# A change to a kernel

A Trainium2 kernel in raw Bass. Each change is traced through the code before it is run; then its result is given, and at the end why.

## The inputs

From the reference program:

~~~python
kernel_name = 'mk_gnn_preln_d4_gnn_r8_3448a7'
~~~

The reference program's inputs, by name, type and shape:

~~~text
x: float32 [12500, 16]
src: int32 [412500]
dst: int32 [412500]
edge_attr_16: float32 [412500, 16]
edge_attr_6: float32 [412500, 6]
edge_attr_8: float32 [412500, 8]
edge_type_90: int32 [412500]
edge_weight: float32 [412500]
node_vec1: float32 [12500, 1]
L0_gnn_weight: float32 [16]
L0_gnn_self_loop_weight: float32 []
L1_gnn_W_msg_tp: float32 [16, 8, 16]
L1_gnn_W_msg_lin: float32 [16, 16]
L1_gnn_W_upd_tp: float32 [16, 16, 16]
L1_gnn_W_upd_lin: float32 [16, 16]
L2_gnn_Ws: float32 [16, 16]
L2_gnn_Wa: float32 [1, 48]
L2_gnn_weight: float32 [30, 16, 16]
L2_gnn_w_comp: float32 [90, 30]
L3_gnn_kW1: float32 [6, 128]
L3_gnn_kb1: float32 [128]
L3_gnn_kW2: float32 [128, 128]
L3_gnn_kb2: float32 [128]
L3_gnn_kW3: float32 [128, 256]
L3_gnn_kb3: float32 [256]
L3_gnn_root_W: float32 [4, 16, 16]
L3_gnn_root_b: float32 [4, 16]
~~~

## The kernel

This version passes the check below. Parts that the changes do not touch are left out, as marked.

~~~python
from contextlib import ExitStack, contextmanager
import numpy as np
import concourse.bass as bass
from concourse import mybir
F32 = mybir.dt.float32
I32 = mybir.dt.int32
BF16 = mybir.dt.bfloat16
F16 = mybir.dt.float16
ALU = mybir.AluOpType
ACT = mybir.ActivationFunctionType
AX = mybir.AxisListType.X
P = 128
N = 12500
E = 412500
D = 16
NQ = -(-N // P)
NP_ = P * NQ
C = 16
G = 4
GROUPS = C // G
HALVES = 2
T = -(-E // (P * C * HALVES)) * C * HALVES
EP = P * T
TURNS = T // (C * HALVES)
DD = D * D
CHUNKS = T // C
CE = C * P
GE = G * P
RELS = 90
BASES = 30
KDIM = 128
# ... lines 32 to 47 left out
    def __init__(self, eng, sem, base=0):
        self.eng, self.sem, self.base, self.n = eng, sem, base, 0
# ... lines 50 to 62 left out
def blockwise(b):
    places = min(8, NQ - 8 * b)
    return b * 128, places, places * D
# ... lines 66 to 68 left out
def build(nc, a, out):
    with ExitStack() as ctx:
        def sb(name, shape, dt=F32, where=ctx):
            return where.enter_context(nc.sbuf_tensor(unique(nc, name), shape, dt))
        def ps(name, shape, where, dt=F32):
            return where.enter_context(nc.psum_tensor(unique(nc, name), shape, dt))
        def dram(name, shape, dt=F32):
            return nc.dram_tensor(name, shape, dt).ap()
        table16 = dram("table16", (NP_, D))
        table32 = dram("table32", (NP_, 2 * D))
        sums16 = dram("sums16", (EP + P, D))
        sums32 = dram("sums32", (EP + P, 2 * D))
        scattered = dram("scattered", (NP_, D))
        added = [dram(f"added{y}", (NP_ + P, D)) for y in range(ADDED)]
        place_row = dram("place_row", (EP + 2 * CE,), F16)
# ... lines 84 to 90 stand in the diff
        tmp = sb("tmp", [P, NQ * D])
        rows = sb("rows", [P, NQ * 2 * D])
        x3, h3, tmp3 = (v[:, :].rearrange("p (q f) -> p q f", f=D) for v in (x, h, tmp))
        rows3 = rows[:, :].rearrange("p (q f) -> p q f", f=2 * D)
        stat = sb("stat", [P, 4, NQ])
        cont = sb("cont", [P, T])
        contz = sb("contz", [P, T])
        joins = sb("joins", [P, P])
        unsorted = sb("unsorted", [P, 1], I32)
# ... lines 100 to 107 stand in the diff
        iota_col = sb("iota_col", [P, 1])
        iota_place = sb("iota_place", [P, RANGE], F16)
        iota_b = sb("iota_b", [P, P], BF16)
# ... lines 111 to 117 left out
        wtp = sb("wtp", [EDGE8, DD])
        wrel = sb("wrel", [RELS, PIECES, DD], BF16)
        wvec = sb("wvec", [P, 3 * D])
        k1 = sb("k1", [EDIM, KDIM])
        k2 = sb("k2", [KDIM, KDIM])
        k3 = sb("k3", [KDIM, DD])
        b1 = sb("b1", [KDIM, 1])
        b2 = sb("b2", [KDIM, 1])
        root_b = sb("root_b", [P, DEPTH, D])
        bd_lin = sb("bd_lin", [P, P])
        bd_out = sb("bd_out", [P, P])
# ... lines 129 to 134 stand in the diff
        source_rows(nc, a, SB)
        relation_weights(nc, a, SB)
        layernorm(nc, SB)
        store_table(nc, h, table16)
        edge_pass(nc, a, SB, "weighted", table16)
        node_slots(nc, SB)
        collect(nc, SB, sums16, D)
        sum_unsorted(nc, a, SB, sums16, D)
        node_update_0(nc, SB)
        layernorm(nc, SB)
# ... lines 145 to 150 stand in the diff
        store_table(nc, rows, table32)
        edge_pass(nc, a, SB, "relational", table32)
        collect(nc, SB, sums32, 2 * D)
# ... lines 154 to 156 left out
        for depth in range(DEPTH):
            kernel_rows(nc, SB, depth)
            store_table(nc, rows, table32)
            edge_pass(nc, a, SB, "kernel_kept" if depth else "kernel_net", table32)
# ... lines 161 to 164 left out
def constants(nc, a, SB):
    g = SB.get
    x, tmp = g("x"), g("tmp")
    loads = [
# ... lines 169 to 178 left out
        (g("k3")[:, :], a["w_k3"]),
        (g("b1")[:, :], a["L3_gnn_kb1"].unsqueeze(1)),
        (g("b2")[:, :], a["L3_gnn_kb2"].unsqueeze(1)),
# ... lines 182 to 194 left out
    with ExitStack() as ctx:
# ... lines 196 to 241 left out
def destinations(nc, a, SB):
    cont, contz, joins = SB["cont"], SB["contz"], SB["joins"]
    with ExitStack() as ctx:
        ti = ctx.enter_context(nc.sbuf_tensor(unique(nc, "ends_i32"), [P, T], I32))
        tmp = ctx.enter_context(nc.sbuf_tensor(unique(nc, "ends_tmp"), [P, T], F32))
        tf = ctx.enter_context(nc.sbuf_tensor(unique(nc, "ends_f32"), [P, T], F32))
# ... lines 248 to 253 left out
        with phase(nc, "loaded", "diag_made", "row_made", "falls_made", "total_made", "dve_step") as (
# ... lines 255 to 265 left out
            def _(dve):
# ... lines 267 to 271 left out
                c.step(dve.tensor_tensor(cont[:, 1:T], tf[:, 1:T], tf[:, 0:T - 1], ALU.is_equal))
# ... lines 273 to 277 left out
                dve.tensor_copy(small[:, 0:1], tf[:, T - 1:T]).then_inc(diag_made, 1)
                c.step(dve.tensor_scalar(SB["srange"][:, :], tf[:, :], tf[:, 0:1], None, ALU.is_equal))
                c.step(dve.tensor_reduce(small[:, 1:2], SB["srange"][:, :], AX, ALU.add))
                c.step(dve.scalar_tensor_tensor(out=small[:, 2:3], in0=SB["iota_col"][:, :], scalar=float(T),
# ... lines 282 to 287 left out
                c.step(dve.tensor_tensor(SB["srange"][:, 1:T], tf[:, 1:T], tf[:, 0:T - 1], ALU.is_lt))
                c.step(dve.tensor_reduce(small[:, 4:5], SB["srange"][:, 1:T], AX, ALU.add))
# ... lines 290 to 298 left out
                split_index(dve, c, tf[:, :], NQ, SB["srange"][:, :], SB["splace"][:, :], ti[:, :], tmp[:, :])
def source_places(nc, a, SB):
    with ExitStack() as ctx:
        ti = ctx.enter_context(nc.sbuf_tensor(unique(nc, "starts_i32"), [P, T], I32))
        tf = ctx.enter_context(nc.sbuf_tensor(unique(nc, "starts_f32"), [P, T], F32))
        tmp = ctx.enter_context(nc.sbuf_tensor(unique(nc, "starts_tmp"), [P, T], F32))
        with phase(nc, "loaded", "dve_step") as (block, loaded, dve_step):
# ... lines 306 to 309 left out
            def _(dve):
# ... lines 311 to 313 left out
                split_index(dve, c, tf[:, :], RANGE, SB["srange"][:, :], SB["splace"][:, :], ti[:, :], tmp[:, :])
def source_rows(nc, a, SB):
    with ExitStack() as ctx:
        def sb(name, shape, dt):
            return ctx.enter_context(nc.sbuf_tensor(unique(nc, name), shape, dt))
        ti, tf = sb("rows_i", [P, T], I32), sb("rows_t", [P, T], F32)
        key, own = sb("rows_key", [P, T], F32), sb("rows_own", [P, T], F32)
        place16, range16 = sb("place16", [P, T], F16), sb("range16", [P, T], F16)
        types_i, types16 = sb("types_i", [P, T], I32), sb("types16", [P, T], F16)
        with phase(nc, "loaded", "types_in", "types_made", "made", "stored", "dve_step") as (block, loaded, types_in, types_made, made, stored, dve_step):
            @block.sync
            def _(sp):
# ... lines 326 to 330 left out
                for row, v in ((SB["place_row"], place16), (SB["range_row"], range16)):
                    sp.dma_start(row[0:EP].rearrange("(p t) -> p t", p=P), v[:, :]).then_inc(stored, 16)
                    sp.dma_start(row[EP:EP + 2 * CE].rearrange("(p t) -> p t", p=P), v[:, 0:2 * C]).then_inc(stored, 16)
# ... lines 334 to 344 left out
def table_parts(nc, table, parts):
    v = table.rearrange("(o r) f -> r o f", o=OWNERS)[:, :, 0:D]
    with ExitStack() as ctx:
# ... lines 348 to 364 left out
def relation_weights(nc, a, SB):
    with ExitStack() as ctx:
# ... lines 367 to 373 left out
        p_rel = ctx.enter_context(nc.psum_tensor(unique(nc, "p_rel"), [RELS, DD], F32))
# ... lines 375 to 449 left out
def turns(eng, body):
    body(0, True)
    with eng.Fori(1, TURNS) as i:
        body(i, False)
def gather_chunk(pool, dst, width, table, idx, done, tiles=C):
    for j in range(tiles):
        pool.indirect_dma_start(
            out=dst[:, j * width:(j + 1) * width], out_offset=None, in_=table,
            in_offset=bass.IndirectOffsetOnAxis(ap=idx[:, j:j + 1], axis=0)).then_inc(done, 16)
# ... lines 459 to 465 stand in the diff
    XE = X * P
    copies = kind != "kernel_net"
    sums = SB["sums32"] if F == 32 else SB["sums16"]
# ... lines 469 to 471 left out
    with ExitStack() as ctx:
        def sb(name, shape, dt=F32):
            return ctx.enter_context(nc.sbuf_tensor(unique(nc, name), shape, dt))
        def ps(name, shape):
            return ctx.enter_context(nc.psum_tensor(unique(nc, name), shape, F32))
# ... lines 477 to 482 left out
        if X:
# ... lines 484 to 489 left out
            in_row = [ps(f"in_row{k}", [P, 512])[:, 0:X * FW] for k in range(HALVES)]
            table_parts(nc, table, tparts)
        if kind == "weighted":
            attr = sb("attr", [P, HALVES, C])
            hist = ps("hist", [P, 512])[:, 0:NQ]
            ohp = sb("ohp", [P, HALVES, C, P], BF16)
# ... lines 496 to 501 stand in the diff
            onehot = sb("onehot", [RELS, HALVES, CE], BF16)
            attr = sb("attr", [P, HALVES, C * D])
            eprod = sb("eprod", [P, C * D])
            esum = sb("esum", [P, C])
            emix = sb("emix", [P, C])
        if kind == "kernel_net":
            attr = sb("attr", [EDIM, HALVES, CE])
# ... lines 509 to 527 stand in the diff
                def load(i, b, first=False):
                    k = i * HALVES + b
                    if not first:
# ... lines 531 to 539 stand in the diff
                    if kind == "relational":
                        sp.dma_start(attr[:, b, :], a["edge_attr_16"][:, bass.ts(k, C * D)]).then_inc(attr_in[b], 16)
                        sp.dma_start(types[:, b, :], SB["type_row"][bass.ts(k, CE)].partition_broadcast(RELS)).then_inc(attr_in[b], 16)
# ... lines 543 to 549 stand in the diff
                        if not (first and b == 0):
                            sp.wait_ge(S["picked_made"], k)
                        load_ranges(k + 1, 1 - b)
                def load_places(k, b):
                    sp.dma_start(place_b[:, b, :], SB["place_row"][bass.ds(k * CE + J0 * P, XE)].partition_broadcast(P)).then_inc(place_in[b], 16)
                def load_ranges(k, b):
                    sp.dma_start(range_b[:, b, :], SB["range_row"][bass.ds(k * CE + J0 * P, XE)].partition_broadcast(P)).then_inc(range_in[b], 16)
                def store(i, b):
                    k = i * HALVES + b
                    sp.wait_ge(out_made, k + 1)
                    sp.dma_start(sums_v[:, bass.ts(k, C * F)], outb[:, b, :, :].rearrange("p j f -> p (j f)")).then_inc(stored[b], 16)
                if X:
# ... lines 562 to 566 left out
                with sp.Fori(1, TURNS) as i:
# ... lines 568 to 570 left out
                for b in range(HALVES):
                    store(TURNS - 1, b)
                for b in range(HALVES):
                    sp.wait_ge(stored[b], 16 * TURNS)
# ... lines 575 to 585 left out
            def _(pe):
# ... lines 587 to 596 left out
                def in_row_sums(k, b):
                    pe.wait_ge(S["picked_made"], k + 1)
                    for j in range(X):
# ... lines 600 to 610 left out
                if X:
# ... lines 612 to 614 left out
                if kind == "weighted":
                    pe.matmul(hist[:, :], SB["zero_b"][:, 0:P], SB["zero_b"][:, 0:NQ], start=True, stop=False, skip_group_check=True)
                    with pe.Fori(0, TURNS) as i:
# ... lines 618 to 621 left out
                            for j in range(C):
                                mm = pe.matmul(hist[:, :], ohp[:, b, j, :], ohq[:, b, j, :], start=False, stop=False, skip_group_check=True)
                            mm.then_inc(S["hot_used"], 1)
# ... lines 625 to 631 stand in the diff
                                           start=(m == 0), stop=(m == len(moving_parts) - 1))
                    mm.then_inc(w_made, 1)
                if kind == "relational":
                    with pe.Fori(0, TURNS) as i:
                        for b in range(HALVES):
                            pe.wait_ge(S["hot_made"], i * HALVES + b + 1)
                            for g in range(GROUPS):
                                matrices(i * HALVES * GROUPS + b * GROUPS + g, g % 2, onehot[:, b, g * GE:(g + 1) * GE],
                                         [SB["wrel"][:, m, :] for m in range(PIECES)])
                                around(i * HALVES + b, b, g)
                    close_sums()
                    return
# ... lines 644 to 652 stand in the diff
                def layer1(i, n):
                    b, g = divmod(n, GROUPS)
                    if g == 0:
                        pe.wait_ge(attr_in[b], (i + 1) * 16)
                    pe.wait_ge(S["h1_ready"], i * 8 + n + 1)
                    mm = pe.matmul(h1p[n % 2][:, :], SB["k1"][:, :], attr[:, b, g * GE:(g + 1) * GE], start=True, stop=True)
                    mm.then_inc(S["h1_made"], 1)
                def layer2(i, n):
                    pe.wait_ge(S["h1_ready"], i * 8 + n + 3)
                    pe.wait_ge(S["h2_ready"], i * 8 + n + 1)
# ... lines 663 to 669 stand in the diff
                    layer1(i, 1)
                    layer2(i, 0)
                    for n in range(last):
# ... lines 673 to 678 left out
            def _(act):
                if kind == "kernel_net":
                    def gelu1(i, n):
# ... lines 682 to 709 stand in the diff
                    return
                def spread_mask(k, b, first):
                    if not first:
                        act.wait_ge(S["scanned"], k - 1)
                    act.activation(mask[:, b, :, :], bcast(contz[:, bass.ts(k, C)], 1, F), ACT.Copy).then_inc(S["mask_made"], 1)
                def turn_out(k, b, i, first):
                    act.wait_ge(S["scanned"], k + 1)
                    if not first:
                        act.wait_ge(stored[b], i * 16)
                    act.activation(outb[:, b, :, :].rearrange("p j f -> p f j"), run[:, b, :, :], ACT.Copy).then_inc(out_made, 1)
# ... lines 720 to 723 left out
                with act.Fori(1, TURNS - 1) as i:
                    for b in range(HALVES):
                        spread_mask(i * HALVES + b + 1, 1 - b, False)
                        turn_out(i * HALVES + b, b, i, False)
                spread_mask(CHUNKS - 1, 1, False)
                for b in range(HALVES):
# ... lines 730 to 742 stand in the diff
                    if not first:
                        dve.wait_ge(w_made, i * 8 + (4 * b - 4))
                    dve.tensor_scalar(onehot[:, b, :], types[:, b, :], SB["iota_col"][0:RELS, 0:1], None, ALU.is_equal).then_inc(S["hot_made"], 1)
                def hot_places(i, b, first):
# ... lines 747 to 749 left out
                    for j in range(C):
                        t = bass.ds(k * C + j, 1)
                        dve.tensor_scalar(ohp[:, b, j, :], SB["iota_b"][:, :], SB["srange"][:, t], None, ALU.is_equal)
                        ins = dve.tensor_scalar(ohq[:, b, j, :], SB["iota_b"][:, 0:NQ], SB["splace"][:, t], None, ALU.is_equal)
# ... lines 754 to 770 left out
                def chunk(i, b, c, first):
                    k = i * HALVES + b
                    rows_v = got[:, b, :].rearrange("p (j f) -> p j f", f=W)
                    if kind == "weighted":
# ... lines 775 to 779 left out
                        dve.wait_ge(attr_in[b], (i + 1) * 16)
# ... lines 781 to 783 left out
                    else:
                        if kind == "kernel_net":
                            c.step(dve.tensor_copy(mask[:, b, :, :], bcast(contz[:, bass.ts(k, C)], 1, F)))
                        if X:
                            hot_rows(k + 2, b, 0, i + 1)
                        if kind == "relational":
                            dve.wait_ge(attr_in[b], (i + 1) * 32)
                            av = attr[:, b, :].rearrange("p (j f) -> p j f", f=D)
                            c.step(dve.tensor_tensor(eprod[:, :].rearrange("p (j f) -> p j f", f=D), av, bcast(SB["wvec"][:, D:2 * D], 1, C), ALU.mult))
                            c.step(dve.tensor_reduce(esum[:, :], eprod[:, :].rearrange("p (j f) -> p j f", f=D), AX, ALU.add))
# ... lines 794 to 803 stand in the diff
                            c.step(dve.tensor_reduce(
                                msg[:, b, 0:D, g * G:(g + 1) * G].rearrange("p o j -> p j o"),
                                prod[:, g % 2, :].rearrange("p (j o i) -> p j o i", j=G, o=D), AX, ALU.add))
                        product(0)
                        for g in range(1, GROUPS):
                            if X:
                                hot_rows(k + 2, b, g, i + 1)
                                if g == GROUPS - 1:
# ... lines 812 to 814 left out
                            if kind == "relational" and b == 0 and g == 2:
                                hot_relations(i, 1, first)
                        if kind == "relational":
                            c.step(dve.tensor_tensor(emix[:, :], esum[:, :], rows_v[:, :, D:D + 1].rearrange("p j f -> p (j f)"), ALU.add))
                        reduce(GROUPS - 1)
                    if kind in ("kernel_net", "kernel_kept"):
                        c.step(dve.tensor_tensor(msg[:, b, :, :], msg[:, b, :, :], rows_v[:, :, D:2 * D].rearrange("p j f -> p f j"), ALU.add))
                    if kind == "relational":
                        dve.sem_inc(got_used[b], 1)
                        c.step(dve.tensor_tensor(msg[:, b, D:2 * D, :], msg[:, b, 0:D, :], bcast(emix[:, :], 1, D), ALU.mult))
                    if kind in ("kernel_net", "kernel_kept"):
                        dve.sem_inc(got_used[b], 1)
                    if kind != "weighted":
                        dve.sem_inc(attr_used[b], 1)
                    c.step(dve.scalar_tensor_tensor(
                        out=msg[:, b, :, 0:1].rearrange("p f j -> p (f j)"), in0=run[:, 1 - b, :, C - 1:C].rearrange("p f j -> p (f j)"),
                        scalar=cont[:, bass.ds(k * C, 1)], in1=msg[:, b, :, 0:1].rearrange("p f j -> p (f j)"), op0=ALU.mult, op1=ALU.add))
                    if copies:
                        dve.wait_ge(S["mask_made"], k + 1)
# ... lines 834 to 838 left out
                    if copies:
                        dve.sem_inc(S["scanned"], 1)
# ... lines 841 to 844 left out
                    if X:
                        pick(k + 1, 1 - b, i + b)
                per_chunk = {"weighted": 4, "relational": 11, "kernel_net": 8, "kernel_kept": 8}[kind]
                def turn(i, first):
                    if kind == "relational":
# ... lines 850 to 854 left out
                if X:
# ... lines 856 to 861 left out
                if kind == "weighted":
                    dve.wait_ge(S["hot_used"], TURNS * HALVES)
                    dve.tensor_copy(SB["inv_deg"][:, :], hist[:, :])
def node_slots(nc, SB):
    deg, node_at, stat = SB["inv_deg"], SB["node_at"], SB["stat"]
    incl, has, t2 = stat[:, 0, :], stat[:, 1, :], stat[:, 2, :]
    with ExitStack() as ctx:
        ones = ctx.enter_context(nc.sbuf_tensor(unique(nc, "slot_ones"), [P, NQ], F32))
        off = ctx.enter_context(nc.psum_tensor(unique(nc, "slot_off"), [P, 1], F32))
        with phase(nc, "scanned", "offset", "dve_step") as (block, scanned, offset, dve_step):
            @block.tensor
            def _(pe):
                pe.wait_ge(scanned, 1)
                pe.matmul(off[:, :], SB["upper"][:, :], incl[:, NQ - 1:NQ], start=True, stop=True).then_inc(offset, 1)
            @block.vector
            def _(dve):
                c = Chain(dve, dve_step)
                c.step(dve.memset(ones[:, :], 1.0))
                dve.tensor_tensor_scan(incl, ones[:, :], deg[:, :], 0.0, ALU.mult, ALU.add).then_inc(scanned, 1)
# ... lines 881 to 888 left out
def collect(nc, SB, sums, F):
    agg = SB["agg"]
    with ExitStack() as ctx:
        fixed = ctx.enter_context(nc.sbuf_tensor(unique(nc, "fixed"), [P, F], F32))
        carry = ctx.enter_context(nc.psum_tensor(unique(nc, "carry"), [P, F], F32))
        with phase(nc, "carried", "fix_in", "fix_made", "fix_out", "all_in") as (block, carried, fix_in, fix_made, fix_out, all_in):
# ... lines 895 to 903 left out
            def _(pool):
                at = bass.IndirectOffsetOnAxis(ap=SB["fix_at"][:, 0:1], axis=0)
# ... lines 906 to 909 left out
                for q in range(NQ):
                    pool.indirect_dma_start(
                        out=agg[:, q * F:(q + 1) * F], out_offset=None, in_=sums,
                        in_offset=bass.IndirectOffsetOnAxis(ap=SB["node_at"][:, q:q + 1], axis=0)).then_inc(all_in, 16)
# ... lines 914 to 926 left out
def edge_pass_scatter(nc, a, SB, table):
    SPLITS = 3
    clear_added(nc, SB)
    with ExitStack() as late:
        result = SB["rows"][:, 0:RANGE]
        ctx = late.enter_context(ExitStack())
        def sb(name, shape, dt=F32):
            return ctx.enter_context(nc.sbuf_tensor(unique(nc, name), shape, dt))
        idx = sb("idx", [P, HALVES, C], I32)
        attr = sb("attr", [EDGE8, HALVES, CE])
        got = sb("got", [P, HALVES, C * D])
        prod = sb("prod", [P, 2, G * DD])
# ... lines 939 to 947 left out
        before = sb("before", [P, ADDED, P], BF16)
# ... lines 949 to 954 left out
        names = ["idx_in0", "idx_in1", "attr_in0", "attr_in1", "got_in0", "got_in1", "got_used0", "got_used1",
                 "w_made", "w_used", "msg_made", "silu_made", "spread_made", "spread_used", "hot_made", "hot_used",
                 "dve_step", "turn_open", "src_in0", "src_in1", "lower_made", "same_summed", "rows_made", "added"]
        with ExitStack() as pctx:
            wmat = [pctx.enter_context(nc.psum_tensor(unique(nc, f"wmat{k}"), [P, G * DD], F32)) for k in range(2)]
            acc = [pctx.enter_context(nc.psum_tensor(unique(nc, f"acc{k}"), [P, 512], F32)) for k in range(BANK)]
            with phase(nc, *names) as (block, *sems):
                S = dict(zip(names, sems))
                idx_in, attr_in, got_in, got_used, src_in = (
                    [S[f"{n}0"], S[f"{n}1"]] for n in ("idx_in", "attr_in", "got_in", "got_used", "src_in"))
                src_flat = a["src_row"].rearrange("p t -> (p t)")
                w_made, w_used = S["w_made"], S["w_used"]
                @block.sync
                def _(sp):
                    def load(i, b, first=False):
                        k = i * HALVES + b
                        if not first:
                            sp.wait_ge(got_in[b], i * (16 * C))
                            sp.wait_ge(w_made, i * 8 + (4 * b - 4))
                        sp.dma_start(idx[:, b, :], a["dst"][:, bass.ts(k, C)]).then_inc(idx_in[b], 16)
                        sp.dma_start(attr[:, b, :], a["edge_attr_8"][:, bass.ts(k, CE)]).then_inc(attr_in[b], 16)
                        if not first:
                            sp.wait_ge(S["spread_made"], k - 1)
                        sp.dma_start(src_b[:, b, :], src_flat[bass.ds(k * CE + HOT * P, ADDED * P)].partition_broadcast(P)).then_inc(src_in[b], 16)
                    for b in range(HALVES):
                        load(0, b, first=True)
                    with sp.Fori(1, TURNS) as i:
# ... lines 982 to 984 left out
                def _(pool):
                    def add(k, b):
# ... lines 987 to 989 left out
                        for y in range(ADDED):
                            pool.indirect_dma_start(
                                out=SB["added"][y], out_offset=bass.IndirectOffsetOnAxis(ap=add_idx[:, b, y:y + 1], axis=0),
# ... lines 993 to 1004 left out
                    for b in range(HALVES):
                        add(CHUNKS - HALVES + b, b)
                    pool.wait_ge(S["added"], CHUNKS * 16 * ADDED + 16)
                @block.tensor
                def _(pe):
                    for k in range(BANK):
                        pe.matmul(acc[k][:, 0:RCOLS], SB["zero_b"][:, 0:P], SB["zero_b"][:, 0:RCOLS], start=True, stop=False, skip_group_check=True)
                    def matrices(k, b, g, first):
                        s = k * GROUPS + g
                        if not (first and s < 2):
                            pe.wait_ge(w_used, s - 1)
                        for j in range(G):
                            t = g * G + j
                            mm = pe.matmul(wmat[g % 2][:, j * DD:(j + 1) * DD], attr[:, b, t * P:(t + 1) * P], SB["wtp"][:, :], start=True, stop=True)
                        mm.then_inc(w_made, 1)
# ... lines 1020 to 1029 left out
                    def sum_same(k, w_count):
                        pe.wait_ge(w_used, w_count)
                        for y in range(ADDED):
                            for s in range(SPLITS):
                                mm = pe.matmul(wmat[0][:, y * D:(y + 1) * D], same[:, y, :], parts[:, s, (HOT + y) * D:(HOT + y + 1) * D],
                                               start=(s == 0), stop=(s == SPLITS - 1))
                        mm.then_inc(S["same_summed"], 1)
                    def turn(i, first=False, last=False):
                        for b in range(HALVES):
                            k = i * HALVES + b
                            behind = not (first and b == 0)
                            matrices(k, b, 1, first)
                            if behind:
                                scatter(k - 1, 1 - b, HOT_GROUPS[0])
                                sum_same(k - 1, k * GROUPS + 1)
                                scatter(k - 1, 1 - b, HOT_GROUPS[1][:1])
                                pe.wait_ge(S["rows_made"], k)
                            matrices(k, b, 2, first)
                            if behind:
                                scatter(k - 1, 1 - b, HOT_GROUPS[1][1:])
                            matrices(k, b, 3, first)
                            if behind:
                                scatter(k - 1, 1 - b, HOT_GROUPS[2])
                            if not (last and b == HALVES - 1):
                                pe.wait_ge(attr_in[1 - b], (i + 1 + b) * 16)
                                matrices(k + 1, 1 - b, 0, False)
                            if behind:
                                scatter(k - 1, 1 - b, HOT_GROUPS[3])
                    pe.wait_ge(attr_in[0], 16)
                    matrices(0, 0, 0, True)
                    turn(0, first=True)
                    with pe.Fori(1, TURNS - 1) as i:
                        turn(i)
                    turn(TURNS - 1, last=True)
                    for tiles in HOT_GROUPS:
                        scatter(CHUNKS - 1, (CHUNKS - 1) % HALVES, tiles)
                    sum_same(CHUNKS - 1, CHUNKS * GROUPS)
# ... lines 1067 to 1077 left out
                def _(dve):
                    dve.tensor_scalar(lower[:, :], SB["iota_row"][:, :], SB["iota_col"][:, 0:1], None, ALU.is_lt).then_inc(S["lower_made"], 1)
                    dve.wait_ge(S["lower_made"], 1)
                    def message(k, b, g, c):
                        rows_v = got[:, b, g * G * D:(g + 1) * G * D].rearrange("p (j f) -> p j f", f=D)
                        s = k * GROUPS + g
                        dve.wait_ge(w_made, s + 1)
                        dve.tensor_tensor(
                            prod[:, g % 2, :].rearrange("p (j o i) -> p j o i", j=G, o=D),
                            wmat[g % 2][:, :].rearrange("p (j o i) -> p j o i", j=G, o=D),
                            bcast(rows_v, 2, D), ALU.mult).then_inc(w_used, 1)
                        dve.wait_ge(w_used, s + 1)
                        c.step(dve.tensor_reduce(
                            msg[:, b, g * G * D:(g + 1) * G * D].rearrange("p (j o) -> p j o", j=G),
                            prod[:, g % 2, :].rearrange("p (j o i) -> p j o i", j=G, o=D), AX, ALU.add))
                    def places(k, g, first):
                        for j in HOT_GROUPS[g]:
                            if not first:
                                dve.wait_ge(S["hot_used"], (k - 1) * HOT + (j + 1))
                            dve.tensor_scalar(hot[:, j, :], SB["iota_place"][:, :], SB["splace"][:, bass.ds(k * C + j, 1)],
# ... lines 1098 to 1100 left out
                        c.step(dve.scalar_tensor_tensor(out=key[:, :], in0=SB["srange"][:, last_tiles], scalar=float(RANGE),
                                                        in1=SB["splace"][:, last_tiles], op0=ALU.mult, op1=ALU.add))
# ... lines 1103 to 1113 left out
                            ins = dve.tensor_scalar(owner[:, o, :], SB["srange"][:, bass.ds(k * C, HOT)], float(o), None, ALU.is_equal)
                        c.step(ins)
                    def take_rows(k, b, first):
# ... lines 1117 to 1119 left out
                        dve.tensor_copy(add_rows[:, b, :], wmat[0][:, 0:ADDED * D]).then_inc(S["rows_made"], 1)
# ... lines 1121 to 1162 left out
                    dve.wait_ge(S["hot_used"], CHUNKS * HOT)
# ... lines 1164 to 1231 left out
def sum_unsorted(nc, a, SB, sums, F):
    SPLITS = 3
    HOTS = 8
    for part in range(F // D):
        with ExitStack() as late:
            result = late.enter_context(nc.sbuf_tensor(unique(nc, "result"), [P, RANGE], F32))
            ctx = late.enter_context(ExitStack())
            def sb(name, shape, dt=F32):
                return ctx.enter_context(nc.sbuf_tensor(unique(nc, name), shape, dt))
# ... lines 1241 to 1252 left out
            with ExitStack() as pctx:
                acc = [pctx.enter_context(nc.psum_tensor(unique(nc, f"acc{k}"), [P, 512], F32)) for k in range(BANK)]
                with phase(nc, "loaded", "spread_made", "hot_made", "hot_used", "dve_step") as (
# ... lines 1256 to 1261 left out
                    def _(sp):
                        def load(k, first):
# ... lines 1264 to 1266 left out
                            sp.dma_start(msg[:, :, :], src[:, bass.ts(k, C), part * D:(part + 1) * D]).then_inc(loaded, 16)
                            sp.dma_start(keys_i[:, :], a["dst"][:, bass.ts(k, C)]).then_inc(loaded, 16)
# ... lines 1269 to 1286 left out
                    def _(dve):
# ... lines 1288 to 1313 left out
                        with when(dve, SB, True):
                            chunks(dve, prepare)
                            dve.wait_ge(hot_used, CHUNKS * C)
# ... lines 1317 to 1320 left out
def node_update_1(nc, SB):
# ... lines 1322 to 1325 left out
    with ExitStack() as ctx:
# ... lines 1327 to 1335 left out
        with phase(nc, "turned", "turn_taken", "mapped", "map_taken", "w_made", "w_used", "reduced", "silu_made",
# ... lines 1337 to 1340 left out
            def _(pe):
                def turn_and_map(n):
                    c0, places, w = blockwise(n)
# ... lines 1344 to 1349 left out
                for n in range(BLOCKS):
                    c0, places, w = blockwise(n)
                    pe.wait_ge(map_taken, n + 1)
                    if n:
                        pe.wait_ge(w_used, n)
                    for q in range(places):
                        mm = pe.matmul(pm[q // 4][:, (q % 4) * DD:(q % 4 + 1) * DD], linT[0:w, n % 2, :], SB["bd_upd"][0:w, q, :], start=True, stop=True)
                    mm.then_inc(w_made, 1)
# ... lines 1358 to 1366 left out
            def _(act):
                for n in range(BLOCKS):
                    c0, places, w = blockwise(n)
# ... lines 1370 to 1374 left out
            def _(dve):
                def take_turned_and_mapped(n):
                    c0, places, w = blockwise(n)
# ... lines 1378 to 1382 left out
                for n in range(BLOCKS):
                    c0, places, w = blockwise(n)
                    dve.wait_ge(w_made, n + 1)
# ... lines 1386 to 1393 left out
                    ins.then_inc(w_used, 1)
                    dve.wait_ge(w_used, n + 1)
                    if n >= 2:
                        dve.wait_ge(silu_made, n - 1)
                    dve.tensor_reduce(u[:, n % 2, 0:w].rearrange("p (q k) -> p q k", q=places),
                                      prod[:, 0:places, :].rearrange("p q (k i) -> p q k i", k=D), AX, ALU.add).then_inc(reduced, 1)
# ... lines 1400 to 1431 left out
def kernel_rows(nc, SB, depth):
    h, tmp, rows3 = SB["h"], SB["tmp"], SB["rows3"]
    with ExitStack() as ctx:
# ... lines 1435 to 1437 left out
        with phase(nc, "turned_p", "turned_s", "mapped", "taken", "dve_step") as (block, turned_p, turned_s, mapped, taken, dve_step):
            @block.tensor
            def _(pe):
                for n in range(BLOCKS):
                    c0, places, w = blockwise(n)
# ... lines 1443 to 1449 left out
            def _(dve):
                dve.tensor_copy(rows3[:, :, 0:D], SB["h3"]).then_inc(dve_step, 1)
                for n in range(BLOCKS):
                    c0, places, w = blockwise(n)
# ... lines 1454 to 1461 left out
def node_update_3(nc, SB, depth):
    h, tmp, tmp3 = SB["h"], SB["tmp"], SB["tmp3"]
    agg3 = SB["agg"][:, 0:NQ * D].rearrange("p (q f) -> p q f", f=D)
    with phase(nc, "summed", "dve_step", "act_step") as (block, summed, dve_step, act_step):
# ... lines 1466 to 1472 left out
        def _(act):
            act.wait_ge(summed, 1)
            act.activation(h[:, :], tmp[:, :], ACT.Gelu_apprx_tanh).then_inc(act_step, 1)
# ... lines 1476 to 1541 left out
~~~

## The check

Each version is built for the chip and then run in the instruction-level simulator with its race detector on. The run must end, and the outputs must be finite and agree with the reference within bounds. A version can fail by a data race, a semaphore race, a deadlock, NaN or inf, wrong values, a read of memory that it has not written, or a refusal by the build. The simulator fills memory that was never written with NaN and refuses most reads of bytes that still belong to an earlier tile. The race detector takes semaphore waits and drains, with what follows from them, as order. Queue order serves between TensorE's matmuls and transposes, except in the row-tile case below; on another engine it does not order a compute instruction's write after an earlier compute instruction's read, whatever the distance. It also counts as data races, when nothing orders them, two engines on one PSUM bank and 32-partition quadrant, reads included; two matmuls from different row tiles of one tiling mode into one bank and quadrant; and two Pool instructions in which different Q7 cores both read or both write the same 16 partitions, the cores being counted from each operand's start partition. A wait on an engine's compute instruction covers its earlier compute instructions. Most reads of SBUF or PSUM bytes last written under another tensor's name are refused, padding included.

## Change 1, to the kernel above

~~~diff
--- before.py
+++ after.py
@@ -84,7 +84,7 @@
         range_row = dram("range_row", (EP + 2 * CE,), F16)
         rel_flat = dram("rel_flat", (D * RELS * D,))
         type_row = dram("type_row", (EP,), F16)
-        kept = dram("kept", (CHUNKS, KDIM, CE))
+        kept = [dram(f"kept{b}", (TURNS * GROUPS, P, G * DD)) for b in range(HALVES)]
         x = sb("x", [P, NQ * D])
         h = sb("h", [P, NQ * D])
         agg = sb("agg", [P, NQ * 2 * D])
@@ -100,8 +100,6 @@
         fix_at = sb("fix_at", [P, 1], I32)
         node_at = sb("node_at", [P, NQ], I32)
         inv_deg = sb("inv_deg", [P, NQ])
-        srange = sb("srange", [P, T])
-        splace = sb("splace", [P, T])
         ident = sb("ident", [P, P])
         upper = sb("upper", [P, P])
         iota_row = sb("iota_row", [P, P])
@@ -129,6 +127,9 @@
         bd_b3 = sb("bd_b3", [P, P])
         bd_root = sb("bd_root", [P, DEPTH, P])
         bd_upd = sb("bd_upd", [P, 8, DD])
+        places = ctx.enter_context(ExitStack())
+        srange = sb("srange", [P, T], where=places)
+        splace = sb("splace", [P, T], where=places)
         SB = dict(locals())
         constants(nc, a, SB)
         destinations(nc, a, SB)
@@ -145,6 +146,7 @@
         store_table(nc, h, table16)
         source_places(nc, a, SB)
         edge_pass_scatter(nc, a, SB, table16)
+        places.close()
         node_update_1(nc, SB)
         layernorm(nc, SB)
         relation_rows(nc, SB)
@@ -459,7 +461,7 @@
 def edge_pass(nc, a, SB, kind, table):
     W = 16 if kind == "weighted" else 32
     F = 32 if kind == "relational" else 16
-    X = {"weighted": 4, "relational": 3, "kernel_net": 0, "kernel_kept": 3}[kind]
+    X = {"weighted": 4, "relational": 3, "kernel_net": 0, "kernel_kept": 4}[kind]
     FW = {"weighted": D, "relational": D + 1, "kernel_net": 0, "kernel_kept": 2 * D}[kind]
     fold = SB["fold_rel"] if kind == "relational" else SB["fold"][:, 0:FW]
     J0 = C - X
@@ -496,6 +498,9 @@
             ohq = sb("ohq", [P, HALVES, C, NQ], BF16)
         if kind != "weighted":
             prod = sb("prod", [P, 2, G * DD])
+        if kind == "kernel_kept":
+            w_in = sb("w_in", [P, HALVES, GROUPS, G * DD])
+        elif kind != "weighted":
             wmat = [ps(f"wmat{k}", [P, G * DD]) for k in range(2)]
         if kind == "relational":
             types = sb("types", [RELS, HALVES, CE], F16)
@@ -509,19 +514,20 @@
             h1p = [ps(f"h1p{k}", [P, GE]) for k in range(2)]
             h2p = [ps(f"h2p{k}", [P, GE]) for k in range(2)]
             h1 = sb("h1", [KDIM, 2, GE])
-            h2 = sb("h2", [KDIM, GROUPS, GE])
-        if kind == "kernel_kept":
-            h2 = sb("h2_in", [KDIM, HALVES, CE])
+            h2 = sb("h2", [KDIM, 2, GE])
+            wcopy = sb("wcopy", [P, GROUPS, G * DD])
         names = ["idx_in0", "idx_in1", "attr_in0", "attr_in1", "got_in0", "got_in1", "got_used0", "got_used1",
                  "attr_used0", "attr_used1", "w_made", "w_used", "h1_made", "h1_ready", "h2_made", "h2_ready",
                  "hot_made", "hot_used", "out_made", "stored0", "stored1", "dve_step", "run_cleared", "turn_open",
                  "place_in0", "place_in1", "range_in0", "range_in1", "place_hot_made", "in_place_made", "picked_made", "in_row_made", "fetched",
-                 "kept0", "kept1", "kept2", "kept3", "mask_made", "scanned"]
+                 "kept0", "kept1", "kept2", "kept3", "mask_made", "scanned", "w_copied",
+                 "w_in0", "w_in1", "w_in2", "w_in3", "w_in4", "w_in5", "w_in6", "w_in7"]
         with phase(nc, *names) as (block, *sems):
             S = dict(zip(names, sems))
             idx_in, attr_in, got_in, got_used, attr_used, stored, place_in, range_in = (
                 [S[f"{n}0"], S[f"{n}1"]] for n in ("idx_in", "attr_in", "got_in", "got_used", "attr_used", "stored", "place_in", "range_in"))
             kept_out = [S[f"kept{n}"] for n in range(GROUPS)]
+            w_landed = [S[f"w_in{n}"] for n in range(HALVES * GROUPS)]
             w_made, w_used, dve_step, out_made = S["w_made"], S["w_used"], S["dve_step"], S["out_made"]
             @block.sync
             def _(sp):
@@ -531,9 +537,7 @@
                         sp.wait_ge(got_in[b], i * (16 * J0))
                     sp.dma_start(idx[:, b, :], a["src"][:, bass.ts(k, C)]).then_inc(idx_in[b], 16)
                     if not first:
-                        if kind == "kernel_kept":
-                            sp.wait_ge(w_made, i * 8 + (4 * b - 4))
-                        else:
+                        if kind != "kernel_kept":
                             sp.wait_ge(attr_used[b], i)
                     if kind == "weighted":
                         sp.dma_start(attr[:, b, :], a["edge_weight"][:, bass.ts(k, C)]).then_inc(attr_in[b], 16)
@@ -543,7 +547,10 @@
                     if kind == "kernel_net":
                         sp.dma_start(attr[:, b, :], a["edge_attr_6"][:, bass.ts(k, CE)]).then_inc(attr_in[b], 16)
                     if kind == "kernel_kept":
-                        sp.dma_start(h2[:, b, :], SB["kept"][bass.ds(k, 1), :, :].rearrange("k d e -> (k d) e")).then_inc(attr_in[b], 16)
+                        for g in range(GROUPS):
+                            if not first:
+                                sp.wait_ge(w_used, (i - 1) * 8 + (4 * b + g + 3))
+                            sp.dma_start(w_in[:, b, g, :], SB["kept"][b][bass.ds(i * GROUPS + g, 1), :, :].rearrange("k p w -> (k p) w")).then_inc(w_landed[b * GROUPS + g], 16)
                     if X:
                         sp.wait_ge(S["place_hot_made"], k * 4 + 4)
                         load_places(k + 2, b)
@@ -625,7 +632,7 @@
                     close_sums()
                     return
                 def matrices(s, s2, weights, moving_parts):
-                    pe.wait_ge(w_used, s + 1)
+                    pe.wait_ge(S["w_copied"] if kind == "kernel_net" else w_used, s + 1)
                     for j in range(G):
                         for m, moving in enumerate(moving_parts):
                             mm = pe.matmul(wmat[s2][:, j * DD:(j + 1) * DD], weights[:, j * P:(j + 1) * P], moving,
@@ -644,9 +651,7 @@
                 if kind == "kernel_kept":
                     with pe.Fori(0, TURNS) as i:
                         for b in range(HALVES):
-                            pe.wait_ge(attr_in[b], (i + 1) * 16)
                             for g in range(GROUPS):
-                                matrices(i * HALVES * GROUPS + b * GROUPS + g, g % 2, h2[:, b, g * GE:(g + 1) * GE], [SB["k3"][:, :]])
                                 around(i * HALVES + b, b, g)
                     close_sums()
                     return
@@ -663,7 +668,7 @@
                     pe.matmul(h2p[n % 2][:, :], SB["k2"][:, :], h1[:, n % 2, :], start=True, stop=True).then_inc(S["h2_made"], 1)
                 def layer3(i, n):
                     pe.wait_ge(S["h2_ready"], i * 8 + n + 3)
-                    matrices(i * 8 + n, n % 2, h2[:, n % GROUPS, :], [SB["k3"][:, :]])
+                    matrices(i * 8 + n, n % 2, h2[:, n % 2, :], [SB["k3"][:, :]])
                 last = HALVES * GROUPS
                 with pe.Fori(0, TURNS) as i:
                     layer1(i, 0)
@@ -682,28 +687,31 @@
                         act.wait_ge(S["h1_made"], i * 8 + n + 1)
                         act.wait_ge(S["h2_made"], i * 8 + n + 1)
                         act.activation(h1[:, n % 2, :], h1p[n % 2][:, :], ACT.Gelu_apprx_tanh, bias=SB["b1"][:, 0:1]).then_inc(S["h1_ready"], 1)
-                    def gelu2(i, n, first):
+                    def gelu2(i, n):
                         act.wait_ge(S["h2_made"], i * 8 + n + 3)
                         act.wait_ge(w_made, i * 8 + n + 1)
+                        act.activation(h2[:, n % 2, :], h2p[n % 2][:, :], ACT.Gelu_apprx_tanh, bias=SB["b2"][:, 0:1]).then_inc(S["h2_ready"], 1)
+                    def keep(i, n, first):
+                        act.wait_ge(w_made, i * 8 + n + 3)
                         if not (first and n < GROUPS):
                             act.wait_ge(kept_out[n % GROUPS], i * 32 + 16 * (n // GROUPS))
-                        act.activation(h2[:, n % GROUPS, :], h2p[n % 2][:, :], ACT.Gelu_apprx_tanh, bias=SB["b2"][:, 0:1]).then_inc(S["h2_ready"], 1)
-                    def keep(i, n):
+                            act.wait_ge(w_used, i * 8 + n - 1)
+                        act.activation(wcopy[:, n % GROUPS, :], wmat[n % 2][:, :], ACT.Copy).then_inc(S["w_copied"], 1)
+                        act.wait_ge(S["w_copied"], i * 8 + n + 3)
                         b, g = divmod(n, GROUPS)
-                        act.wait_ge(S["h2_ready"], i * 8 + n + 3)
-                        act.dma_start(SB["kept"][bass.ds(i * HALVES + b, 1), :, g * GE:(g + 1) * GE].rearrange("k d e -> (k d) e"),
-                                      h2[:, n % GROUPS, :]).then_inc(kept_out[n % GROUPS], 16)
+                        act.dma_start(SB["kept"][b][bass.ds(i * GROUPS + g, 1), :, :].rearrange("k p w -> (k p) w"),
+                                      wcopy[:, n % GROUPS, :]).then_inc(kept_out[n % GROUPS], 16)
                     def turn(i, first):
                         last = HALVES * GROUPS
                         gelu1(i, 0)
                         gelu1(i, 1)
-                        gelu2(i, 0, first)
+                        gelu2(i, 0)
                         for n in range(last):
                             if n + 2 < last:
                                 gelu1(i, n + 2)
-                            keep(i, n)
                             if n + 1 < last:
-                                gelu2(i, n + 1, first)
+                                gelu2(i, n + 1)
+                            keep(i, n, first)
                     turns(act, turn)
                     for n in range(GROUPS):
                         act.wait_ge(kept_out[n], TURNS * HALVES * 16)
@@ -730,13 +738,13 @@
                     turn_out(CHUNKS - HALVES + b, b, TURNS - 1, False)
             @block.vector
             def _(dve):
-                early = 2 if kind == "kernel_net" else 0
+                early = 2
                 dve.memset(run[:, 1, :, :], 0.0).then_inc(S["run_cleared"], 1)
                 dve.wait_ge(S["run_cleared"], 1)
                 if kind != "weighted":
                     dve.sem_inc(w_used, 2)
                 if kind == "kernel_net":
-                    for n in ("h1_ready", "h2_ready", "h2_made", "w_made"):
+                    for n in ("h1_ready", "h2_ready", "h2_made", "w_made", "w_copied"):
                         dve.sem_inc(S[n], 2)
                 def hot_relations(i, b, first):
                     dve.wait_ge(attr_in[b], (i + 1) * 32)
@@ -794,10 +802,18 @@
                         dve.wait_ge(got_in[b], (i + 1) * (16 * J0))
                         s0 = i * HALVES * GROUPS + b * GROUPS
                         def product(g):
-                            dve.wait_ge(w_made, s0 + g + 1 + early)
+                            if kind == "kernel_kept":
+                                dve.wait_ge(w_landed[b * GROUPS + g], i * 16 + 16)
+                                w = w_in[:, b, g, :]
+                            elif kind == "kernel_net":
+                                dve.wait_ge(S["w_copied"], s0 + g + 1 + early)
+                                w = wcopy[:, g, :]
+                            else:
+                                dve.wait_ge(w_made, s0 + g + 1)
+                                w = wmat[g % 2][:, :]
                             dve.tensor_tensor(
                                 prod[:, g % 2, :].rearrange("p (j o i) -> p j o i", j=G, o=D),
-                                wmat[g % 2][:, :].rearrange("p (j o i) -> p j o i", j=G, o=D),
+                                w.rearrange("p (j o i) -> p j o i", j=G, o=D),
                                 bcast(rows_v[:, g * G:(g + 1) * G, 0:D], 2, D), ALU.mult).then_inc(w_used, 1)
                         def reduce(g):
                             dve.wait_ge(w_used, s0 + g + 1 + 2)
~~~

### Trace

1. Hunks in order.
 - `kept` becomes two DRAM tensors, `(TURNS * GROUPS, P, G * DD)` each.
 - `srange`, `splace` move to the end of the allocations, on stack `places`, closed after `edge_pass_scatter`.
 - X for `kernel_kept` goes 3 to 4.
 - `w_in` [P, 2, 4, 1024] replaces `wmat` and `h2_in` in `kernel_kept`.
 - `h2` in `kernel_net` shrinks to 2 slots; `wcopy` [P, 4, 1024] is new.
 - New semaphores: `w_copied`, `w_in0..7`.
 - SP load: old `w_made` wait dropped, four `w_in` loads added under `w_used`.
 - PE: `matrices` waits on `w_copied` in `kernel_net`; `kernel_kept` loses `matrices` and the `attr_in` wait.
 - ACT: `gelu2` loses its `kept_out` wait; `keep` copies PSUM to `wcopy` and stores it.
 - DVE: `early` is 2 always, `w_copied` gets a start of 2, `product` picks its weight source.

2. Sizes. T = ceil(412500/4096)*32 = 101*32 = 3232, TURNS = 101, CHUNKS = 202. Each `kept[b]` has 404 rows; the largest index is 100*4+3 = 403, in bounds. `(k p) w` with k of 1 gives [128, 1024], which matches `wcopy[:, n % GROUPS, :]` and `w_in[:, b, g, :]`.

3. Space. `srange` and `splace` take 2*12928 = 25856 bytes per partition, freed before `relation_rows`. `kernel_net` gains 16384 and loses 4096 (`h2` 8192 to 4096); `kernel_kept` gains 32768, loses 16384, plus a few KiB for X. Both grow by less than the freed bytes, and earlier phases keep their total. PSUM in `kernel_net`: `wmat` 2x2 banks, `h1p` 2, `h2p` 2, so 8 as before; `kernel_kept` drops four.

4. Is `srange` or `splace` read after `places.close()`? Printed uses are `destinations`, `source_places`, `hot_places` (weighted) and the scatter pass, all earlier. `sum_unsorted` loads keys from `a["dst"]`, and `source_places` has by then overwritten these tensors with source indices, so a later reader of them as destinations would already be wrong. The two are the last long-lived allocations, and the phases' own tensors are closed by then.

5. `w_copied` by hand. DVE adds 2. PE `matrices(0)` waits `w_copied` >= 1, `matrices(1)` >= 2, both met by the start value. `keep(0)` waits `w_made` >= 3; `w_made` starts at 2, so this is matrices 0. Its activation brings `w_copied` to 3. `matrices(2)`, writing `wmat[0]`, waits >= 3, the copy out of `wmat[0]`. For s = 807 the wait is 808 = 2 + 806, thus copies 0 to 805, and 805 is the copy of the same slot. Can an ACT increment precede the DVE's 2? `keep(0)` needs matrices 0, which needs that start value, so no. This also keeps PE and ACT apart in the banks, since DVE no longer reads `wmat`.

6. `wcopy` slots. `keep(i,n)` overwrites slot n%4, last read by product n-4 and by the store of n-4. Product n-4 leaves `w_used` at 2 + i*8 + n-4+1 = i*8+n-1, the value awaited. `kept_out[n%4]` has 2i + n//4 earlier stores, 16 each: i*32 + 16*(n//4), matching. The first four copies of turn 0 have no earlier user. n=4, i=0: waits `kept_out[0]` >= 16 and `w_used` >= 3. In a middle trip i=50, n=0: 1600 and 399, and product 396 of the run leaves 2+397 = 399. The store itself follows `act.wait_ge(S["w_copied"], i * 8 + n + 3)`, the copy's completion. The product waits s0+g+1+2, the same count. One store per semaphore is in flight, as the Trainium skill's DMA page advises.

7. `h2` with two slots. `gelu2(n)` waits `w_made` >= i*8+n+1, that is 2 + (n-1): matrices 0..n-2, so layer 3 has finished reading slot n%2. `layer3` waits `h2_ready` i*8+n+3, its own gelu. The store no longer reads `h2`, which is why `gelu2` may lose the `kept_out` wait.

8. Does the new ACT order lock up? ACT runs gelu1(n+2), gelu2(n+1), keep(n). gelu2(n+1) needs matrices n-1; those need keep(n-3), already past. keep(n) needs matrices n, which needs gelu2(n) and keep(n-2), both earlier, and product n-4, which needs keep(n-4). At a turn's edge, gelu2(i+1, 0) needs matrices (i, 6), which follow keep(i, 4). PE lines 673 to 678 are left out, but the printed waits place no ACT step behind a later one. No cycle shows.

9. `kernel_kept` loading. For i=1, b=0, g=0 SP waits `w_used` >= 3: start 2 plus product 0. For i=1, b=1, g=3: 10 = 2 + 8. For i=100, b=1, g=3: 99*8+10 = 802 = 2 + 800, product (99,1,3). The product waits `w_landed[b*4+g]` >= i*16+16, one DMA per slot per turn. The bytes were written by `kernel_net` at depth 0, after whose turns ACT waits `kept_out[n]` >= 101*2*16, so every row has landed before the next phase.

10. Can SP's wait on product 3 of chunk k-2 stall that chunk? After it SP loads places k+2 and ranges k+1, and the range load waits `picked_made` >= k, reached by `pick(k-1)` at the end of chunk k-2, later than product 3. Places k+2 are used by `hot_rows(k+2)` in chunk k. So SP's new wait comes no later than one it already had.

11. PE lost the pacing of `matrices` in `kernel_kept`. Could `in_row_sums(k)` now overrun its reader? It waits `picked_made` >= k+1, the DVE's pick of chunk k, issued at the end of chunk k-1. The copy of `in_row` for k-2 sits in left-out lines (812 to 814, near group 3); if on DVE before product 3 of chunk k-2, it precedes that pick. In `around`, lines 600 to 610 are unseen, so in_place pacing cannot be fully checked.

12. X = 4. J0 = 12; idx and `got_in` waits use J0; XE = 512 is one fp32 bank; `in_row` uses 4*32 = 128 of 512 columns; tiles 12 to 15 are exactly group 3, so rows are still wanted no sooner than product 3. The last load starts at 203*2048 + 12*128 and ends at 204*2048 = EP + 2*CE, in bounds.

13. `early`: printed uses only in the `kernel_net` branch. `attr_in` loses both its incrementer and its printed waiter in `kernel_kept`; relational still waits `w_made` without offset.

14. Riskiest new access: ACT's write into `wcopy[:, n % GROUPS, :]` against the DVE product and the store, closed by the `w_used` and `kept_out` waits of `keep`. No fault follows from printed lines; the remaining risk is the unseen pacing of `around`. The forecast is a pass.

Verdict before the run: it passes the check (chance of passing: 82 in 100).

### Result

The version passed the check. It also gave the right result on a Trainium2 chip.

## Why change 1 passed

A near version was refused by the build:

~~~text
AssertionError: ran out of SBUF while allocating tensor w_in_12998 (dt.float32[128, 2, 4, 1024]); need 32768B, have 27584B (base=201760, top=229344)
  line 1551, in kernel: build(nc, aps, out)
  line 160, in build: edge_pass(nc, a, SB, "kernel_kept" if depth else "kernel_net", table32)
  line 500, in edge_pass: w_in = sb("w_in", [P, HALVES, GROUPS, G * DD])
  line 474, in sb: return ctx.enter_context(nc.sbuf_tensor(unique(nc, name), shape, dt))
~~~

From that version to this one (the hunks that bear on the fault; 4 others are left out):

~~~diff
--- before.py
+++ after.py
@@ -101,6 +101,4 @@
         node_at = sb("node_at", [P, NQ], I32)
         inv_deg = sb("inv_deg", [P, NQ])
-        srange = sb("srange", [P, T])
-        splace = sb("splace", [P, T])
         ident = sb("ident", [P, P])
         upper = sb("upper", [P, P])
@@ -130,4 +128,7 @@
         bd_root = sb("bd_root", [P, DEPTH, P])
         bd_upd = sb("bd_upd", [P, 8, DD])
+        places = ctx.enter_context(ExitStack())
+        srange = sb("srange", [P, T], where=places)
+        splace = sb("splace", [P, T], where=places)
         SB = dict(locals())
         constants(nc, a, SB)
@@ -146,4 +147,5 @@
         source_places(nc, a, SB)
         edge_pass_scatter(nc, a, SB, table16)
+        places.close()
         node_update_1(nc, SB)
         layernorm(nc, SB)
~~~

The place where it could most easily have broken is space in `kernel_kept`: `w_in = sb("w_in", [P, HALVES, GROUPS, G * DD])` takes 2 * 4 * 1024 * 4 = 32768 bytes per partition. In the near version `srange` and `splace` still stood, each [P, 3232] in F32, together 25856 bytes, though the last printed use is the scatter pass. The message states the rule: the build refuses a tensor larger than what lies between base and top, and 229344 - 201760 = 27584 is 5184 too little.

This version allocates the two last, with `where=places`, and runs `places.close()` after `edge_pass_scatter`. Being on top of the long-lived tensors, their bytes return to the free run. With the other allocations unchanged, 27584 + 25856 = 53440 bytes are free at that point; `w_in` leaves 20672 for what follows it. The pass shows that this sufficed. No printed line reads either tensor after the close.

The four other hunks in which the two versions differ are not printed. The message says nothing about them; that the near version would have passed otherwise is not run. In this version, `act.wait_ge(w_used, i * 8 + n - 1)` holds the copy until product n-4 has read its slot.

The trace in hindsight. The forecast was right. Step 3 decided it: 25856 bytes freed against a net growth of 16384 plus the part for X, and the near version's shortage of 5184 confirms that this margin mattered. The part for X, "a few KiB", was a guess, as those tensors are left out; the run settles that it fits. Step 4 closed the lifetime from printed uses only, and the pass settles the unseen ones on the executed paths for the simulator. Steps 8 and 11 rested on left-out PE lines; step 11 rested also on the left-out DVE lines 812 to 814, as did step 12's order at group 3. The pass settles these doubts for this schedule. Recounted: 808 = 2 + 806, 399 = 2 + 397, 802 = 2 + 800, and 203 * 2048 + 1536 + 512 = 204 * 2048.

To carry over. When a change adds a large per-phase SBUF tensor and frees others early, compare the bytes freed with the net growth in each later phase, and check that the freed tensors were allocated last and have no later reader.
